# A change to a kernel

A Trainium2 kernel in raw Bass. Each change is traced through the code before it is run; then its result is given, and at the end why.

## The inputs

From the reference program:

~~~python
kernel_name = 'mk_gnn_preln_d4_gnn_r64_153d70'
~~~

The reference program's inputs, by name, type and shape:

~~~text
x: float32 [50000, 128]
src: int32 [12500]
dst: int32 [12500]
edge_attr_128: float32 [12500, 128]
edge_weight: float32 [12500]
L0_gnn_W1: float32 [128, 128]
L0_gnn_b1: float32 [128]
L0_gnn_W2: float32 [128, 128]
L0_gnn_b2: float32 [128]
L0_gnn_W3: float32 [128, 128]
L0_gnn_b3: float32 [128]
L0_gnn_Wl: float32 [128, 128]
L0_gnn_bl: float32 [128]
L1_gnn_eps: float32 [1]
L1_gnn_W1: float32 [128, 256]
L1_gnn_b1: float32 [256]
L1_gnn_gamma1: float32 [256]
L1_gnn_beta1: float32 [256]
L1_gnn_W2: float32 [256, 128]
L1_gnn_b2: float32 [128]
L1_gnn_gamma2: float32 [128]
L1_gnn_beta2: float32 [128]
L2_gnn_W_h_weight: float32 [128, 128]
L2_gnn_W_h_bias: float32 [128]
L3_gnn_W1: float32 [128, 128]
L3_gnn_b1: float32 [128]
L3_gnn_W2: float32 [128, 128]
L3_gnn_b2: float32 [128]
~~~

## The kernel

This version passes the check below. Parts that the changes do not touch are left out, as marked.

~~~python
import concourse.bass as bass
from concourse import mybir
from contextlib import ExitStack
import collections
import itertools
import numpy as np
F32 = mybir.dt.float32
BF16 = mybir.dt.bfloat16
I32 = mybir.dt.int32
ALU = mybir.AluOpType
AF = mybir.ActivationFunctionType
P = 128
# ... lines 13 to 17 left out
SUB = (4, 3)
IT = NT // sum(SUB)
# ... lines 20 to 32 left out
assert NT % sum(SUB) == 0 and DG % 2 == 0 and GROUPS % 2 == 0
def build(nc, x, src, dst, attr, ew, W01, b01, W02, b02, W03, b03, W0l, b0l, eps1, W11, b11, ga1, be1,
# ... lines 35 to 48 left out
    def sems(name, n):
        return [sem(f"{name}{i}") for i in range(n)]
# ... lines 51 to 66 left out
    def group_rows(table, g):
        return table[bass.ds(g * GR, GR), :].rearrange("(p j) d -> p j d", j=4)
    def edge_rows(table, base, tile, nt):
        return table[bass.ds(tile * P + base, nt * P), :].rearrange("(t p) d -> p t d", p=P)
    def first_tile(i, b):
        return i * sum(SUB) + b * SUB[0]
# ... lines 73 to 78 left out
    msg_tab = [dram(f"msg_tab{k}", (2 * RR, D)) for k in range(4)]
    step_tab = [dram(f"step_tab{k}", (2 * RR, D)) for k in range(2)]
    last_tab = dram("last_tab", (2 * RR, D))
    x1_tab = dram("x1_tab", (GROUPS * GR, D))
    hin_tab = dram("hin_tab", (GROUPS * GR, D))
    y2_tab = dram("y2_tab", (GROUPS, P, 512))
    E0, S0 = DR, DR + RR
    keep = sb(top, "keep", [P, EP], BF16)
    RS = sb(top, "RS", [P, NT, D])
    ident = sb(top, "ident", [P, P])
    ones3 = sb(top, "ones3", [3, P], BF16)
    neghalf = sb(top, "neghalf", [P, 2])
    lneps = sb(top, "lneps", [P, 1])
    epsc = sb(top, "epsc", [P, 2])
    wht, w31, w32 = (sb(top, n, [P, D]) for n in ("wht", "w31", "w32"))
    w11 = sb(top, "w11", [P, 2 * D])
    w12 = sb(top, "w12", [P, 2, D])
    col = sb(top, "col", [P, 12])
    C_B01, C_B02, C_B31, C_B12, C_GA2, C_BE2, C_B11, C_GA1, C_BE1 = 0, 1, 2, 3, 4, 5, 6, 8, 10
    rbh = sb(top, "rbh", [P, D])
    split_x1 = sb(top, "split_x1", [3, 512], BF16)
    split_out = sb(top, "split_out", [3, 512], BF16)
    split_r6 = sb(top, "split_r6", [3, 512], BF16)
    inv_cnt = sb(top, "inv_cnt", [P, NT])
    uu = sb(top, "uu", [P, NT])
    end_i = sb(top, "end_i", [P, NT], I32)
    row_i = sb(top, "row_i", [P, NT], I32)
    gram = sb(top, "gram", [P, 130])
    bn1 = sb(top, "bn1", [P, 4])
    bn2 = sb(top, "bn2", [P, 2])
    G = [sb(top, f"h_G{b}", [P, 4, D]) for b in range(2)]
    M = [sb(top, f"h_M{b}", [P, 4, D]) for b in range(2)]
    T = [sb(top, f"h_T{b}", [P, 4 * P]) for b in range(2)]
    Z = [sb(top, f"h_Z{b}", [P, 4, D]) for b in range(2)]
    PH = [ps(top, f"h_P{b}") for b in range(2)]
    GR_ = [G, M]
    h_got, h_msg, h_turn = [sems(f"h_got{u}_", 2) for u in range(2)], sem("h_msg"), sem("h_turn")
    h_sum, h_prod, h_z, h_out = sem("h_sum"), sem("h_prod"), sem("h_z"), sem("h_out")
    h_ld, h_st, h_mid = sems("h_ld", 2), sems("h_st", 2), sem("h_mid")
    HN = 2 * IT
    PLAIN = 4
    class Norm:
        def __init__(self, ctx, tag, widths, on_act=None):
            self.widths, self.on_act = widths if callable(widths) else lambda j: widths, on_act
            n = 8 if callable(widths) else 4 + widths[1]
            self.st, self.mv = sb(ctx, f"{tag}_st", [P, n, 6]), sb(ctx, f"{tag}_mv", [P, n, 2])
            self.sd, self.r0, self.rs, self.nm = (sb(ctx, f"{tag}_{k}", [P, n]) for k in ("sd", "r0", "rs", "nm"))
            self.stats, self.moments, self.std = sem(f"{tag}_stats"), sem(f"{tag}_moments"), sem(f"{tag}_std")
            self.rstd0, self.rstd = sem(f"{tag}_rstd0"), sem(f"{tag}_rstd")
            self.shifted = sem(f"{tag}_shifted") if on_act else None
            self.normed = sem(f"{tag}_normed")
        def n(self, j):
            return 4 + self.widths(j)[1]
        def dve_stats(self, dve, j, b, rows):
            if b == 0:
                after(dve, self.moments, j)
            for k in range(self.widths(j)[b]):
                last = nc.vector.bn_stats(self.st[:, 4 * b + k, :], rows[:, k, :])
            if b == 1:
                last.then_inc(self.stats, 1)
        def dve_moments(self, dve, j):
            wait_apart(dve, (self.stats, j + 1),
                       *([(self.shifted, j)] if self.on_act else []),
                       *([] if self.on_act == "all" else [(self.normed, 2 * j)]))
            for k in range(self.n(j)):
                last = nc.vector.bn_aggr(self.mv[:, k, :], self.st[:, k, :])
            last.then_inc(self.moments, 1)
        def act_std(self, act, j):
            act.wait_ge(self.moments, j + 1)
            after(act, self.rstd, j)
            nc.scalar.activation(self.sd[:, 0:self.n(j)], self.mv[:, 0:self.n(j), 1], AF.Sqrt, bias=lneps[:, 0:1]).then_inc(self.std, 1)
        def dve_rstd(self, dve, j, mask=None, masked=None):
            dve.wait_ge(self.std, j + 1)
            after(dve, self.normed, 2 * j)
            n = self.n(j)
            if mask is not None:
                nc.vector.reciprocal(self.r0[:, 0:n], self.sd[:, 0:n]).then_inc(self.rstd0, 1)
                dve.wait_ge(self.rstd0, (j if masked is None else masked) + 1)
                nc.vector.tensor_tensor(self.rs[:, 0:n], self.r0[:, 0:n], mask, ALU.mult).then_inc(self.rstd, 1)
            else:
                nc.vector.reciprocal(self.rs[:, 0:n], self.sd[:, 0:n]).then_inc(self.rstd, 1)
            if self.on_act:
                dve.wait_ge(self.rstd, j + 1)
                nc.vector.scalar_tensor_tensor(self.nm[:, 0:n], self.mv[:, 0:n, 0], -1.0, self.rs[:, 0:n],
                                               ALU.mult, ALU.mult).then_inc(self.shifted, 1)
        def dve_apply(self, dve, j, b, rows, normed):
            dve.wait_ge(self.rstd, j + 1)
            for k in range(self.widths(j)[b]):
                c = 4 * b + k
                last = nc.vector.tensor_scalar(normed[:, k, :], rows[:, k, :], self.mv[:, c, 0:1], self.rs[:, c:c + 1],
                                               ALU.subtract, ALU.mult)
            last.then_inc(self.normed, 1)
        def act_apply(self, act, j, b, rows, normed):
            act.wait_ge(self.shifted, j + 1)
            for k in range(self.widths(j)[b]):
                c = 4 * b + k
                last = nc.scalar.activation(normed[:, k, :], rows[:, k, :], AF.Relu, scale=self.rs[:, c:c + 1],
                                            bias=self.nm[:, c:c + 1])
            last.then_inc(self.normed, 1)
    def peeled(eng, n, body):
        body(0)
        with eng.Fori(1, n) as i:
            body(i)
    def peeled2(eng, n, body):
        body(0, 0, 0)
        body(1, 0, 1)
        with eng.Fori(1, n // 2) as k:
            for u in range(2):
                body(2 * k + u, k, u)
    class Hop:
        def __init__(self, h, kind, table, W=None, scale=None, bias=None, store=None):
            self.h, self.kind, self.table, self.W, self.scale, self.bias, self.store = h, kind, table, W, scale, bias, store
        def at(self, i, b):
            return self.h * HN + 2 * i + b, (self.h - 1) * IT + i, first_tile(i, b), SUB[b]
        def pool_gather(self, pool, i, b):
# ... lines 194 to 201 stand in the diff
                    self.pool_gather(pool, i, b)
        def dve_messages(self, dve, i, b, features=None, features_in=None, own=None):
            n, use, t, nt = self.at(i, b)
            rows = GR_[i % 2][b]
            if self.kind == "own":
                weights, ends = own
                after(dve, h_turn, n - 3)
                for j in range(nt):
                    last = nc.vector.scalar_tensor_tensor(rows[:, j, :], RS[:, t + j, :], weights[:, t + j:t + j + 1], ends[b][:, j, :],
                                                          ALU.mult, ALU.add)
            else:
                dve.wait_ge(h_got[i % 2][b], (use // 2 + 1) * (16 * nt))
            if self.kind == "gcn":
                for j in range(nt):
                    last = nc.vector.scalar_tensor_tensor(rows[:, j, :], rows[:, j, :], wE[:, t + j:t + j + 1], RS[:, t + j, :],
                                                          ALU.mult, ALU.add)
            if self.kind == "mean":
                dve.wait_ge(features_in[b], 16 * (i + 1))
                nc.vector.tensor_tensor(rows[:, 0:nt, :], rows[:, 0:nt, :], features[b][:, 0:nt, :], ALU.add).then_inc(h_mid, 1)
                dve.wait_ge(h_mid, 2 * i + b + 1)
                dve.wait_ge(m_v, 2 * i + b + 1)
                last = nc.vector.tensor_tensor(rows[:, 0:nt, :], rows[:, 0:nt, :], RS[:, t:t + nt, :], ALU.add)
            last.then_inc(h_msg, 1)
        def pe_turn(self, pe, i, b):
            n, use, t, nt = self.at(i, b)
            pe.wait_ge(h_msg, n + 1)
            after(pe, h_z, n - 1)
            for j in range(nt):
                last = nc.tensor.transpose(PH[b][:, j * P:(j + 1) * P], GR_[i % 2][b][:, j, :], ident[:, :])
            last.then_inc(h_turn, 1)
        def dve_sum(self, dve, i, b):
            n, use, t, nt = self.at(i, b)
            dve.wait_ge(h_turn, n + 1)
            after(dve, h_sum, n)
            after(dve, h_prod, n - 1)
            w = SUB[1 - b] * P
            nc.vector.tensor_tensor_scan(T[b][:, 0:nt * P], keep[:, bass.ds(t * P, nt * P)], PH[b][:, 0:nt * P],
                                         T[1 - b][:, w - 1:w], ALU.mult, ALU.add).then_inc(h_sum, 1)
        def pe_prod(self, pe, i, b):
            n, use, t, nt = self.at(i, b)
# ... lines 242 to 249 left out
        def dve_affine(self, dve, i, b):
            n, use, t, nt = self.at(i, b)
            dve.wait_ge(h_prod, n + 1)
            after(dve, h_out, n - 1)
            for j in range(nt):
                last = nc.vector.scalar_tensor_tensor(Z[b][:, j, :], PH[b][:, j * P:(j + 1) * P], self.scale[:, bass.ds(t + j, 1)],
# ... lines 256 to 298 left out
    RING = 3
    def is_e(s):
        return chain[s] == "E"
    def width(s):
        return SUB if is_e(s) else (4, 4)
# ... lines 304 to 309 left out
    def x_need(s, b):
        used = [r for r in range(s % RING, s + 1, RING) if is_e(r) == is_e(s)]
        return len(used) * 16 * (SUB[b] if is_e(s) else 1)
# ... lines 313 to 345 left out
    X = [two(f"XR{k}_", [P, 4, D]) for k in range(RING)]
# ... lines 347 to 358 left out
    sn, mn = Norm(ctx, "s_ln", SUB, on_act="all"), Norm(ctx, "m_ln", SUB, on_act="all")
# ... lines 360 to 374 left out
    slots_set, slot_got, row_set = sem("slots_set"), sems("slot_got", 4), sem("row_set")
    free_dve, free_pe, terms_set, rows_st = sem("free_dve"), sem("free_pe"), sem("terms_set"), sem("rows_st")
    x_in, x_got = [sems(f"x_in{k}", 2) for k in range(RING)], [sems(f"x_got{k}", 2) for k in range(RING)]
# ... lines 378 to 380 left out
    x1_st, hin_st = sems("x1_st", 2), sems("hin_st", 2)
    back1, back2, r1_set, r2_set, r1_st, r2_st = (sem("h1_back"), sem("h2_back"), sem("r1_set"), sem("r2_set"), sems("r1_st", 2),
                                                  sems("r2_st", 2))
    xd_got, xd_st, xd_ld, wd_set, m_x1_st, m_h_st, m_v = ([sems(f"xd_got{k}", 2) for k in range(2)], [sems(f"xd_st{k}", 2) for k in range(2)], sems("xd_ld", 4),
                                                                 sem("wd_set"), sems("m_x1_st", 4), sems("m_h_st", 2),
                                                                 sem("m_v"))
    feat_in, feat_pad, mh_st, mh_ones = sems("feat_in", 2), sem("feat_pad"), sems("mh_st", 2), sem("mh_ones")
# ... lines 388 to 397 left out
    with nc.Block() as block:
        @block.sync
        def _(sp):
# ... lines 401 to 416 left out
            def hin_store(s, b):
                sp.wait_ge(ln2.normed, 2 * s + b + 1)
                if is_e(s):
                    i, nt = number(s), SUB[b]
# ... lines 421 to 428 left out
            def e_rows(s, table, rows, ready, done):
                i = number(s)
                for b, nt in enumerate(SUB):
                    sp.wait_ge(ready, 2 * i + b + 1)
                    sp.dma_start(edge_rows(table, 0, first_tile(i, b), nt), rows[b][:, 0:nt, 0:D]).then_inc(done[b], 16)
            def step(s):
# ... lines 435 to 439 left out
                for b in range(2):
                    sp.wait_ge(x1, 2 * s + b + 1)
                    x_load(s + RING, b)
                    if is_e(s):
                        i, nt = number(s), SUB[b]
# ... lines 445 to 449 left out
            def xd_load(i):
                for b, nt in enumerate(SUB):
# ... lines 452 to 456 left out
                    else:
                        sp.wait_ge(h_out, hops[2].at(i - 2, b)[0] + 1)
                    sp.dma_start(XD[u][b][:, 0:nt, :], edge_rows(xd_tab, 0, first_tile(i, b), nt)).then_inc(xd_ld[2 * u + b], 16)
            def features(i):
                for b, nt in enumerate(SUB):
                    n, use, t, nt = mean.at(i, b)
# ... lines 463 to 472 left out
            def m_store(i):
                for b, nt in enumerate(SUB):
                    sp.wait_ge(mn.normed, 2 * i + b + 1)
                    sp.dma_start(edge_rows(msg_tab[3], RR, first_tile(i, b), nt), HR[b][:, 0:nt, :]).then_inc(m_h_st[b], 16)
            def raw_store(i):
                for b, nt in enumerate(SUB):
                    sp.wait_ge(xd_got[i % 2][b], 16 * nt * (i // 2 + 1))
                    sp.dma_start(edge_rows(xd_tab, 0, first_tile(i, b), nt), XD[i % 2][b][:, 0:nt, :]).then_inc(xd_st[i % 2][b], 16)
            def it_stores(hop, i):
# ... lines 482 to 485 left out
                for b in range(2):
                    n, use, t, nt = hop.at(i, b)
# ... lines 488 to 490 left out
                    elif hop.h == 2:
# ... lines 492 to 547 left out
        def _(pool):
# ... lines 549 to 579 left out
            for i in range(IT):
                s = E_STEP[i]
                for b, nt in enumerate(SUB):
                    t = first_tile(i, b)
                    after(pool, x1, 2 * (s - RING) + b + 1)
                    for j in range(nt):
                        pool.indirect_dma_start(out=X[s % RING][b][:, j, :], out_offset=None, in_=x[:, :],
                                                in_offset=bass.IndirectOffsetOnAxis(ap=src_i[:, t + j:t + j + 1], axis=0)).then_inc(x_got[s % RING][b], 16)
# ... lines 588 to 592 left out
                if i:
                    pool.wait_ge(x_got[s % RING][1], x_need(s, 1))
                    for t in itertools.islice(scatters, NT if i == IT - 1 else 8):
                        after(pool, slots_set, 16 * (t - t % 4))
                        pool.indirect_dma_start(out=node_tab[:, :], out_offset=bass.IndirectOffsetOnAxis(ap=end_i[:, t:t + 1], axis=0),
                                                in_=own_v[:, t, :], in_offset=None, bounds_check=N - 1, oob_is_err=False).then_inc(slots_set, 16)
            def raw(i):
                for b, nt in enumerate(SUB):
# ... lines 601 to 603 left out
                    if b == 1:
                        pool.wait_ge(xd_got[i % 2][0], 16 * SUB[0] * (i // 2 + 1))
                    for j in range(nt):
                        pool.indirect_dma_start(out=XD[i % 2][b][:, j, :], out_offset=None, in_=x[:, :],
                                                in_offset=bass.IndirectOffsetOnAxis(ap=dst_i[:, t + j:t + j + 1], axis=0)).then_inc(xd_got[i % 2][b], 16)
# ... lines 609 to 611 left out
            for i in range(IT):
                after(pool, wd_set, i - 3)
                pool.wait_ge(xd_got[i % 2][1], 16 * SUB[1] * (i // 2 + 1))
                for t in range(first_tile(i, 0), first_tile(i + 1, 0)):
                    if t == first_tile(i, 1):
                        pool.wait_ge(slot_got[i % 4], 16 * (sum(SUB) * (i // 4) + SUB[0]))
                    pool.indirect_dma_start(out=src_v[:, t, :], out_offset=None, in_=node_tab[:, :],
                                            in_offset=bass.IndirectOffsetOnAxis(ap=src_i[:, t:t + 1], axis=0)).then_inc(slot_got[i % 4], 16)
                pool.wait_ge(slot_got[i % 4], 16 * sum(SUB) * (i // 4 + 1))
# ... lines 621 to 637 left out
        def _(pe):
# ... lines 639 to 677 left out
            def back(s, b, which):
                i, nt = number(s), SUB[b]
# ... lines 680 to 704 left out
            def gram_mean(i):
                for b, nt in enumerate(SUB):
                    n = mean.at(i, b)[0]
# ... lines 708 to 729 left out
            for k, sl in enumerate(slots):
# ... lines 731 to 759 left out
                if is_e(s):
                    for b in range(2):
                        back(s, b, 0)
# ... lines 763 to 768 left out
                if is_e(s):
                    for b in range(2):
                        back(s, b, 1)
# ... lines 772 to 779 left out
        def _(act):
# ... lines 781 to 828 left out
            def h(s, b, which):
                dst_h, c, ready, done, used, back = ((H1, C_B01, m1, e1, m2, back1), (H2, C_B02, m2, e2, m3, back2))[which]
# ... lines 831 to 833 left out
                if s and is_e(s - 1):
                    act.wait_ge(back, 2 * number(s - 1) + b + 1)
# ... lines 836 to 840 left out
            def r1_rows(s, b):
                i, nt = number(s), SUB[b]
# ... lines 843 to 855 left out
            def m_scaled(i):
                for b, nt in enumerate(SUB):
# ... lines 858 to 863 left out
            def it_rows(hop, i):
                for b in range(2):
                    n, use, t, nt = hop.at(i, b)
# ... lines 867 to 871 left out
                    elif hop.h == 3:
# ... lines 873 to 932 left out
        def _(dve):
# ... lines 934 to 1037 left out
            def free_counts(k):
# ... lines 1039 to 1041 left out
                elif k == 1:
# ... lines 1043 to 1045 left out
                elif k == 2:
# ... lines 1047 to 1076 left out
            def r2_rows(s):
                i = number(s)
                for b, nt in enumerate(SUB):
# ... lines 1080 to 1082 left out
            def s_moments(i):
                for b, nt in enumerate(SUB):
# ... lines 1085 to 1102 left out
            def x1_ends(hop, i):
                for b in range(2):
                    n, use, t, nt = hop.at(i, b)
# ... lines 1106 to 1108 left out
            def m_moments(i):
                for b in range(2):
                    dve.wait_ge(h_out, hops[2].at(i, b)[0] + 1)
# ... lines 1112 to 1115 left out
            def rows_of():
# ... lines 1117 to 1120 left out
                nc.vector.tensor_tensor(row_i[:, :], t3[:, :], e_f[:, :], ALU.add).then_inc(row_set, 1)
# ... lines 1122 to 1126 left out
            for k, sl in enumerate(slots):
                s = sl.step
                first, second = (sl.its + (None, None))[:2]
# ... lines 1130 to 1137 left out
                if first:
                    messages(*first, 0)
                if s:
                    rstd2(s - 1)
                if first:
                    messages(*first, 1)
# ... lines 1144 to 1208 left out
    with nc.Block() as block:
        @block.scalar
        def _(act):
            nc.scalar.activation(gram2[:, :], PG[:, 0:PG_S + D + 1], AF.Copy, scale=1.0 / N).then_inc(g_cp, 1)
        @block.gpsimd
        def _(pool):
# ... lines 1215 to 1218 left out
        def _(pe):
# ... lines 1220 to 1232 left out
        def _(dve):
# ... lines 1234 to 1267 left out
    b_in, b_turn, b_ht, b_p1, b_z, b_p2, b_y, b_rec, b_st = (sems("b_in", 2), sem("b_turn"), sem("b_ht"), sems("b_p1_", 2),
                                                            sems("b_z_", 2), sem("b_p2"), sem("b_y"), sem("b_rec"), sems("b_st", 2))
    BPAIRS = GROUPS // 2
    BT, BQ2 = PH, [PG, PB1]
    with nc.Block() as block:
        @block.sync
        def _(sp):
            def load(j, ends=(False, False)):
                for b in range(2):
                    after(sp, b_turn, 2 * j + b - 1)
                    if ends[b]:
                        rows = hin_tab[bass.ds((2 * j + b) * GR, GR), :].rearrange("(k p) d -> p k d", p=P)
# ... lines 1280 to 1282 left out
            def store(j):
                for b in range(2):
                    sp.wait_ge(b_y, 2 * j + b + 1)
                    sp.dma_start(y2_tab[bass.ds(2 * j + b, 1), :, :].rearrange("o p r -> p (o r)"), Y[b][:, :]).then_inc(b_st[b], 16)
# ... lines 1287 to 1302 left out
        def _(pe):
# ... lines 1304 to 1338 left out
        def _(act):
# ... lines 1340 to 1361 left out
        def _(dve):
            def it(j):
                for b in range(2):
# ... lines 1365 to 1370 left out
                    nc.vector.bn_stats(rec[:, bass.ds(q, 1), :].rearrange("p o s -> p (o s)"), Y[b][:, :]).then_inc(b_rec, 1)
            peeled(dve, BPAIRS, it)
    end(ctx2)
    with nc.Block() as block:
        @block.vector
        def _(dve):
# ... lines 1377 to 1400 left out
        def _(pool):
# ... lines 1402 to 1428 left out
    Slot3 = collections.namedtuple("Slot3", "pair its")
    slots, left = [Slot3(j, ()) for j in range(D0)], collections.deque(range(D0, NJ))
    LAST_PAIRS = IT // 2 - 3
    for w in range(STEPS):
        slots.append(Slot3(left.popleft(), ()))
        for i in range(0, IT, 2):
            with_pair = w < STEPS - 1 or i // 2 < LAST_PAIRS
            slots.append(Slot3(left.popleft() if with_pair else None, (w * IT + i, w * IT + i + 1)))
    F_SLOT = len(slots)
    slots.append(Slot3(left.popleft(), ()))
    for i in range(0, IT, 2):
        slots.append(Slot3(left.popleft() if left else None, (STEPS * IT + i, STEPS * IT + i + 1)))
    assert not left and slots[-1].pair is None
    LASTW, F0 = (STEPS - 1) * IT, STEPS * IT
    FIRST_FREE = 2 * (sum(sl.pair is not None for sl in slots if sl.its and sl.its[0] >= F0) + 1) + 2
    def hop_at(i, b):
        return 2 * i + b, first_tile(i % IT, b), SUB[b]
    XS = sb(ctx, "XS", [P, NT, D])
    CR = 24
    LH = sb(ctx, "l_LH", [P, 2 * IT * P], BF16)
    VB = sb(ctx, "l_VB", [2 * CR, STEPS, 512], BF16)
    DU = [LH[:, :].bitcast(F32)[:, u * sum(SUB) * P:(u + 1) * sum(SUB) * P] for u in range(2)]
    ZR = [Z, [sb(ctx, f"l_Z{b}", [P, 4, D]) for b in range(2)]]
    ring = lambda n: [[sb(ctx, f"l_{n}{r}{b}", [P, 4, D]) for b in range(2)] for r in range(2)]
    Y, X1, X2, NR = ring("Y"), ring("X1"), ring("X2"), ring("NR")
    HT, O = ([sb(ctx, f"l_{n}{b}", [P, 4, D]) for b in range(2)] for n in ("HT", "O"))
    XB = [[ps(ctx, f"l_XB{r}{b}") for b in range(2)] for r in range(2)]
    PC = [ps(ctx, f"l_PC{b}") for b in range(2)]
    N_BLOCKS, BLOCKS_A_SLOT = 16 + 4 * sum(SUB), 2
    assert D0 * BLOCKS_A_SLOT >= N_BLOCKS
    def turned_in(j, b):
        return XB[j % 2][b] if is_d(j) else (PC, PH)[j % 2][b]
    ln1 = Norm(ctx, "l_ln1", lambda j: (width(j, 0), width(j, 1)), on_act="all")
    ln2 = Norm(ctx, "l_ln2", lambda j: (4, 4), on_act="all")
    pn = Norm(ctx, "p_ln", SUB, on_act="all")
    y_in, x1_in = ([sems(f"{n}{r}_", 2) for r in range(2)] for n in ("y_in", "x1_in"))
    z_set, turned, x2_set, x3_sum, turned2, h_set, p1_set, tanh_set, p2_set, o_set, x3_set = (sem(n) for n in (
        "z_set", "turned", "x2_set", "x3_sum", "turned2", "ht_set", "p1_set", "tanh_set", "p2_set", "o_set", "x3_set"))
    normed2 = sems("normed2_", 2)
    o_st, s_st, r_st = sems("o_st", 2), sems("s_st", 2), [sems(f"r_st{r}_", 2) for r in range(2)]
    blocks_zero, blocks_in, du_in = sem("blocks_zero"), sem("blocks_in"), sems("du_in", 2)
    wk_got = [sems(f"wk_got{u}_", 2) for u in range(2)]
    wk_turn, wk_sum, wk_prod, wk_z, wk_out, wk_st, l_st = (sem("wk_turn"), sem("wk_sum"), sem("wk_prod"), sem("wk_z"), sem("wk_out"),
                                                      sems("wk_st", 2), sems("l_st", 2))
    x3s_set, f_msg, f_th, f_prod, f_o, scattered = (sem("x3s_set"), sem("f_msg"), sem("f_th"), sem("f_prod"), sem("f_o"),
                                                    sems("scattered", 2))
    def r_stores(j, b):
        return sum(32 for p in range(j) if p % 2 == j % 2 and kind(p, b) == "E")
    def o_stores(j, b):
        return 16 * no2(j, b)
    def rows2(j, b):
        return X2[j % 2][b] if full(j, b) else _Rows(XS, 4 * group(j, b))
    with nc.Block() as block:
        @block.sync
        def _(sp):
            def load_y(j):
                if j < NJ:
                    for b in range(2):
                        g = group(j, b) + {"D": 0, "E": DG, "S": DG + RG}[kind(j, b)]
                        after(sp, turned, 2 * (j - 2) + b + 1)
                        sp.dma_start(Y[j % 2][b][:, :, :].rearrange("p t d -> p (t d)"),
                                     y2_tab[g:g + 1, :, :].rearrange("o p r -> p (o r)")).then_inc(y_in[j % 2][b], 16)
            def load_x1(j):
                if j < NJ:
                    for b in range(2):
                        g = group(j, b)
                        after(sp, x2_set, 2 * (j - 2) + b + 1)
                        rows = {"D": lambda: group_rows(x1_tab, g), "E": lambda: group_rows(x1_tab, DG + g),
                                "S": lambda: edge_rows(x1_tab, S0, 4 * g, 4)}[kind(j, b)]()
                        sp.dma_start(X1[j % 2][b][:, :, :], rows).then_inc(x1_in[j % 2][b], 16)
            def store_r(j):
                for b in range(2):
                    g = group(j, b)
                    sp.wait_ge(ln1.normed, 2 * j + b + 1)
                    if kind(j, b) == "S":
                        n = width(j, b)
                        sp.dma_start(edge_rows(step_tab[0], RR, 4 * g, n), RS[:, 4 * g:4 * g + n, :]).then_inc(s_st[b], 16)
                    else:
                        for table in step_tab:
                            sp.dma_start(group_rows(table, g), NR[j % 2][b][:, :, :]).then_inc(r_st[j % 2][b], 16)
            def store_e(j):
                for b in range(2):
# ... lines 1511 to 1521 left out
            def block_loads():
                for typ in range(2):
                    for k in range(4):
                        for p in range(2):
                            r = typ * CR + 6 * k + 3 * p
                            yield VB[r:r + 3, :, k * P:(k + 1) * P], terms_d[typ, :, :, :]
                            for b in range(2):
                                if k < SUB[b]:
                                    rows = counts_d[2 * typ + p, :, :].rearrange("(i s) e -> i s e", s=sum(SUB))[:, first_tile(0, b) + k, :]
                                    yield LH[r:r + 3, :].rearrange("r (i h e) -> r i h e", h=2, e=P)[:, :, b, :], rows.partition_broadcast(3)
            def load_factors(i):
                if F0 <= i < F0 + IT:
# ... lines 1534 to 1538 left out
                    sp.dma_start(DU[i % 2], dinv_d[0, t * P:(t + sum(SUB)) * P].partition_broadcast(P)).then_inc(du_in[i % 2], 16)
# ... lines 1540 to 1557 left out
            for place, sl in enumerate(slots):
                j = sl.pair
                if j is not None and j < D0:
                    for to, rows in itertools.islice(blocks, BLOCKS_A_SLOT):
                        sp.wait_ge(blocks_zero, 2)
                        sp.dma_start(to, rows).then_inc(blocks_in, 16)
                if place == F_SLOT:
                    end_store(IT - 1)
                    load_factors(F0)
                    load_factors(F0 + 1)
                if j is not None:
                    if 0 < j <= D0:
                        store_r(j - 1)
                    load_y(j + 2)
                    load_x1(j + 2)
                    if MIX < j <= D0:
                        store_e(j - 1)
                for i in sl.its[:1]:
                    hop_store(i)
                    if i >= F0:
                        load_factors(i + 2)
                    if LASTW < i < F0:
                        end_store(i - LASTW - 1)
                if late is not None:
                    store_out(late)
                for i in sl.its[1:]:
                    hop_store(i)
                    if i >= F0:
                        load_factors(i + 2)
                    if LASTW < i < F0:
                        end_store(i - LASTW - 1)
                late = j if j is not None and is_d(j) else None
            for b in range(2):
                sp.wait_ge(o_st[b], o_stores(NJ, b))
        @block.gpsimd
        def _(pool):
            def gather(i):
                table = step_tab[i // IT % 2] if i < F0 else last_tab
                for b in range(2):
# ... lines 1597 to 1602 stand in the diff
                for b in range(2):
                    n, t, nt = hop_at(i, b)
                    pool.wait_ge(f_o, 2 * i + b + 1)
                    for k in range(nt):
                        pool.indirect_dma_start(out=out[:, :], out_offset=bass.IndirectOffsetOnAxis(ap=end_i[:, t + k:t + k + 1], axis=0),
                                                in_=XS[:, t + k, :], in_offset=None, bounds_check=N - 1,
                                                oob_is_err=False).then_inc(scattered[b], 16)
            nc.gpsimd.memset(LH[:, :], 0.0).then_inc(blocks_zero, 1)
            nc.gpsimd.memset(VB[:, :, :], 0.0).then_inc(blocks_zero, 1)
            for b in range(2):
                pool.wait_ge(s_st[b], 16 * (SP_N + b))
                for r in range(2):
                    pool.wait_ge(r_st[r][b], r_stores(D0 + (D0 + r) % 2, b))
            for w in range(STEPS + 1):
                for b in range(2):
                    if 0 < w < STEPS:
                        pool.wait_ge(wk_st[b], 16 * IT * w)
                    if w == STEPS:
                        pool.wait_ge(l_st[b], 16 * IT)
                        pool.wait_ge(o_st[b], o_stores(D0, b))
                for i in range(IT):
                    gather(w * IT + i)
                    if w == STEPS and i >= FIRST_FREE:
                        if i == FIRST_FREE:
                            for b in range(2):
                                pool.wait_ge(o_st[b], o_stores(NJ, b))
                        scatter(i - FIRST_FREE)
            for i in range(IT - FIRST_FREE, IT):
                scatter(i)
            for b, nt in enumerate(SUB):
                pool.wait_ge(scattered[b], 16 * nt * IT)
        @block.tensor
        def _(pe):
            pc_user = [(x2_set, 2 * (D0 - 1 - (D0 - 1) % 2) + b + 1) for b in range(2)]
            ph_user = [(x2_set, 2 * (D0 - 2 + (D0 - 1) % 2) + b + 1) for b in range(2)]
            def turn(j):
                for b in range(2):
                    q = 2 * j + b
                    pe.wait_ge(z_set, q + 1)
                    if is_d(j - 2):
                        pe.wait_ge(o_set, 2 * (j - 2 - D0) + b + 1)
                    elif is_d(j):
# ... lines 1645 to 1647 left out
                    for k in range(4):
                        last = nc.tensor.transpose(turned_in(j, b)[:, k * P:(k + 1) * P], Y[j % 2][b][:, k, :], ident[:, :])
                    last.then_inc(turned, 1)
            def x3(j):
                for b in range(2):
                    if full(j, b):
                        r = j % 2
                        pe.wait_ge(ln1.normed, 2 * j + b + 1)
                        if not is_d(j) and full(j - 2, b):
                            pe.wait_ge(normed2[b], no2(j - 2, b) + 1)
                        nc.tensor.matmul(XB[r][b][:, :], ones3[:, :], split_r6[:, :], start=True, stop=False)
                        if not is_d(j):
                            nc.tensor.matmul(XB[r][b][:, :], ident[:, :], X2[r][b][:, :, :].rearrange("p t d -> p (t d)"), start=False, stop=False)
                        nc.tensor.matmul(XB[r][b][:, :], ident[:, :], NR[r][b][:, :, :].rearrange("p t d -> p (t d)"), start=False,
                                         stop=True).then_inc(x3_sum, 1)
            def turn2(j):
                for b in range(2):
                    pe.wait_ge(normed2[b], no2(j, b) + 1)
                    pe.wait_ge(*pc_user[b])
                    for k in range(4):
                        last = nc.tensor.transpose(PC[b][:, k * P:(k + 1) * P], NR[j % 2][b][:, k, :], ident[:, :])
                    last.then_inc(turned2, 1)
            def prod(j):
                for b in range(2):
                    n = 2 * (j - D0) + b
                    pe.wait_ge(h_set, n + 1)
                    nc.tensor.matmul(PC[b][:, :], w31[:, :], HT[b][:, :, :].rearrange("p t d -> p (t d)"), start=True, stop=True).then_inc(p1_set, 1)
            def rows(j):
                for b in range(2):
                    n = 2 * (j - D0) + b
                    pe.wait_ge(tanh_set, n + 1)
                    pc_user[b] = (tanh_set, n + 1)
                    nc.tensor.matmul(XB[j % 2][b][:, :], ones3[:, :], split_out[:, :], start=True, stop=False)
                    for k in range(4):
                        last = nc.tensor.matmul(XB[j % 2][b][:, k * P:(k + 1) * P], HT[b][:, k, :], w32[:, :], start=False, stop=(k == 3))
                    last.then_inc(p2_set, 1)
            def hop_turn(i):
                for b in range(2):
                    n, t, nt = hop_at(i, b)
                    got = GR_[i % 2][b]
                    if i < F0:
                        pe.wait_ge(wk_got[i % 2][b], (i // 2 + 1) * 16 * nt)
                    else:
                        pe.wait_ge(f_msg, n - 2 * F0 + 1)
                    pe.wait_ge(*((wk_z, n - 1) if i else ph_user[b]))
                    for k in range(nt):
                        last = nc.tensor.transpose(PH[b][:, k * P:(k + 1) * P], got[:, k, :], ident[:, :])
                    last.then_inc(wk_turn, 1)
            def hop_prod(i):
                for b in range(2):
                    n, t, nt = hop_at(i, b)
                    pe.wait_ge(wk_sum, n + 1)
                    if i < F0:
                        w, h = i // IT, 2 * (i % IT) + b
                        rows = CR if w == 0 else 2 * CR
                        if i == 0:
                            pe.wait_ge(blocks_in, 16 * N_BLOCKS)
                        nc.tensor.matmul(PH[b][:, 0:nt * P], LH[0:rows, h * P:(h + 1) * P], VB[0:rows, w, 0:nt * P], start=True, stop=False)
                        for k in range(nt):
                            last = nc.tensor.matmul(PH[b][:, k * P:(k + 1) * P], T[b][:, k * P:(k + 1) * P], wht[:, :], start=False, stop=(k == nt - 1))
                    else:
                        last = nc.tensor.matmul(PH[b][:, 0:nt * P], w31[:, :], T[b][:, 0:nt * P], start=True, stop=True)
                    last.then_inc(wk_prod, 1)
            def end_prod(i):
                for b in range(2):
                    n, t, nt = hop_at(i, b)
                    pe.wait_ge(f_th, n + 1)
                    pe.wait_ge(*pc_user[b])
                    pc_user[b] = (f_o, n + 1)
                    nc.tensor.matmul(PC[b][:, 0:nt * P], ones3[:, :], split_out[:, 0:nt * P], start=True, stop=False)
                    for k in range(nt):
                        last = nc.tensor.matmul(PC[b][:, k * P:(k + 1) * P], ZR[i % 2][b][:, k, :], w32[:, :], start=False, stop=(k == nt - 1))
                    last.then_inc(f_prod, 1)
            late = None
            for place, sl in enumerate(slots):
                j, its = sl.pair, sl.its
                if j is not None:
                    turn(j)
                if j is not None and MIX < j <= D0:
                    x3(j - 1)
                for i in its[:1]:
                    hop_turn(i)
                if late is not None:
# ... lines 1731 to 1734 left out
                if late is not None:
# ... lines 1736 to 1741 left out
                if j is not None and is_d(j):
# ... lines 1743 to 1745 left out
                late = j if j is not None and is_d(j) else None
# ... lines 1747 to 1749 left out
        def _(act):
# ... lines 1751 to 1804 left out
            for place, sl in enumerate(slots):
# ... lines 1806 to 1809 left out
                if late is not None:
                    h(late)
                behind_edges = j is not None and MIX < j <= D0
                if behind_edges:
                    z(j + 1)
                if j is not None:
# ... lines 1816 to 1820 left out
                if late is not None:
# ... lines 1822 to 1825 left out
                if j is not None:
# ... lines 1827 to 1835 left out
                if j is not None and is_d(j):
# ... lines 1837 to 1840 left out
                if j is not None and is_d(j):
                    norm2(j)
                late = j if j is not None and is_d(j) else None
# ... lines 1844 to 1846 left out
        def _(dve):
            def x2(j):
                for b in range(2):
# ... lines 1850 to 1852 left out
                    if full(j, b):
                        if j >= 2 and is_d(j - 2):
                            dve.wait_ge(o_set, 2 * (j - 2 - D0) + b + 1)
                        elif j >= 2 and full(j - 2, b):
# ... lines 1857 to 1865 left out
                ln1.dve_moments(dve, j)
            def stats2(j):
                j2 = j - MIX
                after(dve, ln2.moments, j2)
                for b in range(2):
                    if full(j, b):
                        dve.wait_ge(x3_sum, no2(j, 0) + no2(j, 1) + (b + 1 if j > MIX else 1))
                    if is_d(j):
                        nc.vector.tensor_tensor(X2[j % 2][b][:, :, :], X2[j % 2][b][:, :, :],
                                                XB[j % 2][b][:, :].rearrange("p (t d) -> p t d", d=D), ALU.add).then_inc(x3_set, 1)
                for b in range(2):
                    if is_d(j):
                        dve.wait_ge(x3_set, 2 * (j - D0) + b + 1)
                    for k in range(4):
                        rows = X2[j % 2][b][:, k, :] if is_d(j) else XB[j % 2][b if full(j, b) else 0][:, k * D:(k + 1) * D]
                        last = nc.vector.bn_stats(ln2.st[:, 4 * b + k, :], rows)
                last.then_inc(ln2.stats, 1)
                wait_apart(dve, (ln2.stats, j2 + 1), (ln2.shifted, j2))
                for k in range(8):
                    last = nc.vector.bn_aggr(ln2.mv[:, k, :], ln2.st[:, k, :])
                last.then_inc(ln2.moments, 1)
            def rows_out(j):
                for b in range(2):
                    r = j % 2
                    dve.wait_ge(p2_set, 2 * (j - D0) + b + 1)
                    dve.wait_ge(o_st[b], o_stores(j, b))
                    nc.vector.tensor_tensor(O[b][:, :, :], X2[r][b][:, :, :], XB[r][b][:, :].rearrange("p (t d) -> p t d", d=D),
                                            ALU.add).then_inc(o_set, 1)
            def rstd2(j):
                j2 = j - MIX
                dve.wait_ge(ln2.std, j2 + 1)
                if j2:
                    for b in range(2):
                        after(dve, normed2[b], no2(j, b))
                nc.vector.reciprocal(ln2.rs[:, :], ln2.sd[:, :]).then_inc(ln2.rstd, 1)
                dve.wait_ge(ln2.rstd, j2 + 1)
                nc.vector.scalar_tensor_tensor(ln2.nm[:, :], ln2.mv[:, :, 0], -1.0, ln2.rs[:, :], ALU.mult, ALU.mult).then_inc(ln2.shifted, 1)
            def messages(i):
                for b in range(2):
                    n, t, nt = hop_at(i, b)
                    dve.wait_ge(wk_got[i % 2][b], (i // 2 + 1) * 16 * nt)
                    dve.wait_ge(pn.normed, n - 2 * F0 + 1)
                    got = GR_[i % 2][b][:, 0:nt, :]
                    nc.vector.tensor_tensor(got, got, RS[:, t:t + nt, :], ALU.add).then_inc(f_msg, 1)
            def sums(i):
                for b in range(2):
                    n, t, nt = hop_at(i, b)
                    dve.wait_ge(wk_turn, n + 1)
                    after(dve, wk_sum, n)
                    after(dve, wk_prod, n - 1)
                    w = SUB[1 - b] * P
                    nc.vector.tensor_tensor_scan(T[b][:, 0:nt * P], keep[:, t * P:(t + nt) * P], PH[b][:, 0:nt * P], T[1 - b][:, w - 1:w],
                                                 ALU.mult, ALU.add).then_inc(wk_sum, 1)
            def affine(i, b):
                n, t, nt = hop_at(i, b)
                dve.wait_ge(wk_prod, n + 1)
                after(dve, wk_out, n - 1)
                nc.vector.tensor_tensor(Z[b][:, 0:nt, :], PH[b][:, 0:nt * P].rearrange("p (t d) -> p t d", d=D),
                                        inv_cnt[:, t:t + nt].unsqueeze(2).broadcast_to([P, nt, D]), ALU.mult).then_inc(wk_z, 1)
            def end_scale(i):
                for b in range(2):
                    n, t, nt = hop_at(i, b)
                    at = b * SUB[0] * P
                    dve.wait_ge(wk_prod, n + 1)
                    dve.wait_ge(du_in[i % 2], 16 * ((i - F0) // 2 + 1))
                    if i < F0 + 2:
                        dve.wait_ge(wk_out, 2 * F0)
                    else:
                        dve.wait_ge(f_prod, n - 2 * F0 - 3)
                    nc.vector.tensor_tensor(ZR[i % 2][b][:, 0:nt, :].rearrange("p t d -> p (t d)"), PH[b][:, 0:nt * P],
                                            DU[i % 2][:, at:at + nt * P], ALU.mult).then_inc(wk_z, 1)
            def update(i):
                for b in range(2):
                    n, t, nt = hop_at(i, b)
                    dve.wait_ge(wk_z, n + 1)
                    nc.vector.scalar_tensor_tensor(RS[:, t:t + nt, :], Z[b][:, 0:nt, :], 0.0, RS[:, t:t + nt, :], ALU.max, ALU.add).then_inc(wk_out, 1)
            def end_stats(i):
                for b in range(2):
                    n, t, nt = hop_at(LASTW + i, b)
                    dve.wait_ge(wk_out, n + 1)
                    nc.vector.tensor_tensor(XS[:, t:t + nt, :], XS[:, t:t + nt, :], RS[:, t:t + nt, :], ALU.add).then_inc(x3s_set, 1)
# ... lines 1947 to 1959 left out
            for place, sl in enumerate(slots):
# ... lines 1961 to 1964 left out
                if j is not None:
# ... lines 1966 to 1974 left out
                if j is not None and j > D0 or j is not None and j <= MIX:
# ... lines 1976 to 1991 left out
                if late is not None:
# ... lines 1993 to 1997 left out
                if j is not None and is_d(j):
# ... lines 1999 to 2006 left out
                if j is not None and is_d(j):
# ... lines 2008 to 2014 left out
                late = j if j is not None and is_d(j) else None
# ... lines 2016 to 2019 left out
class _Rows:
    def __init__(self, array, tile):
        self.array, self.tile = array, tile
    def __getitem__(self, at):
        parts, j, cols = at
        return self.array[parts, bass.ds(self.tile + j, 1), cols].rearrange("p o d -> p (o d)")
# ... lines 2026 to 2041 left out
~~~

## The check

Each version is built for the chip and then run in the instruction-level simulator with its race detector on. The run must end, and the outputs must be finite and agree with the reference within bounds. A version can fail by a data race, a semaphore race, a deadlock, NaN or inf, wrong values, a read of memory that it has not written, or a refusal by the build. The simulator fills memory that was never written with NaN and refuses most reads of bytes that still belong to an earlier tile.

## Change 1, to the kernel above

~~~diff
--- before.py
+++ after.py
@@ -194,8 +194,20 @@
             n, use, t, nt = self.at(i, b)
             after(pool, h_turn, n - 3)
             for j in range(nt):
+                got, first, per, back = self.two_before(i, b, j)
+                if got is not None:
+                    pool.wait_ge(got, 16 * (first // 2 * per + back))
                 pool.indirect_dma_start(out=GR_[i % 2][b][:, j, :], out_offset=None, in_=self.table[:, :],
                                         in_offset=bass.IndirectOffsetOnAxis(ap=row_i[:, t + j:t + j + 1], axis=0)).then_inc(h_got[i % 2][b], 16)
+        def two_before(self, i, b, j):
+            n, use, t, nt = self.at(i, b)
+            if j >= 2:
+                return h_got[i % 2][b], use, nt, j - 1
+            if b == 1:
+                return h_got[i % 2][0], use, SUB[0], SUB[0] - 1 + j
+            if i:
+                return h_got[(i - 1) % 2][1], use - 1, SUB[1], SUB[1] - 1 + j
+            return None, 0, 0, 0
         def pool_gathers(self, pool):
             for i in range(IT):
                 for b in range(2):
@@ -1597,6 +1609,12 @@
                     n, t, nt = hop_at(i, b)
                     after(pool, wk_turn, n - 3)
                     for k in range(nt):
+                        if k >= 2:
+                            pool.wait_ge(wk_got[i % 2][b], 16 * (i // 2 * nt + k - 1))
+                        elif b == 1:
+                            pool.wait_ge(wk_got[i % 2][0], 16 * (i // 2 * SUB[0] + SUB[0] - 1 + k))
+                        elif i:
+                            pool.wait_ge(wk_got[(i - 1) % 2][1], 16 * ((i - 1) // 2 * SUB[1] + SUB[1] - 1 + k))
                         pool.indirect_dma_start(out=GR_[i % 2][b][:, k, :], out_offset=None, in_=table[:, :],
                                                 in_offset=bass.IndirectOffsetOnAxis(ap=row_i[:, t + k:t + k + 1], axis=0)).then_inc(wk_got[i % 2][b], 16)
             def scatter(i):
~~~

### Trace

1. Inventory, in diff order.
 - Hunk 1a, `pool_gather`: before each indirect gather on the Pool queue there is now a wait on an `h_got[..][..]` semaphore. Destinations `GR_[i % 2][b][:, j, :]`, offsets `row_i`, and the increment are unchanged.
 - Hunk 1b: new method `two_before`, returning a semaphore, a use number, a per-use tile count and a tile count inside that use.
 - Hunk 2, `gather(i)` in the last block: the same idea with `wk_got[..][..]`, written inline for k >= 2, b == 1 and i > 0.
 - No new buffer, bank, shape or operand appears.

2. Names and space. `two_before` is a method of `Hop` reached through `self`. It uses `self.at`, `h_got` and `SUB`, all defined in the enclosing `build`. In `gather`, `wk_got`, `n`, `t` and `nt` come from the block and `hop_at`. Nothing is allocated. This closes at once.

3. Does the arithmetic name the intended gather? `at` gives use = (h - 1) * IT + i, and `SUB = (4, 3)`.
 - Hop 1, i = 0, b = 0: use 0, nt 4. j = 0 and 1 return None. j = 2 gives 16 * (0 + 1) = 16; j = 3 gives 32.
 - i = 0, b = 1: j = 0 gives `h_got[0][0]` >= 16 * 3 = 48; j = 1 gives 64; j = 2 gives `h_got[0][1]` >= 16.
 - i = 1, b = 0: j = 0 gives `h_got[0][1]`, first = 0, per 3, back 2, so 32; j = 1 gives 48; j = 2 gives `h_got[1][0]` >= 16.
 - i = 2, b = 0, j = 2: use 2, 16 * (1 * 4 + 1) = 80.
 The slots are walked as `range(0, IT, 2)` with i + 1 paired, so IT is even, and use // 2 counts earlier uses of the same parity across hops. That matches the consumer's `(use // 2 + 1) * (16 * nt)`. The counts name the gather two places earlier.

4. Can a wait hang? Each new wait asks for no more than what has already been issued on the same Pool queue. At i = 0, b = 0, j = 2, gathers 0 and 1 are issued, 32 increments will come, and 16 is asked. At the last tile of a use with b = 1, j = 2, two gathers of `h_got[..][1]` are issued in this use and one is asked. A DMA needs nothing further from Pool once issued. No cycle through these waits exists, so deadlock is closed.

5. Hunk 2 by hand, i running over all walks.
 - i = 0, b = 0: k = 2 waits `wk_got[0][0]` >= 16, k = 3 waits 32.
 - i = 0, b = 1: k = 0 waits `wk_got[0][0]` >= 48, k = 1 waits 64, k = 2 waits `wk_got[0][1]` >= 16.
 - i = 1, b = 0: k = 0 waits `wk_got[0][1]` >= 16 * (0 + 2 + 0) = 32, k = 1 waits 48.
 - A middle trip i = 5, b = 0, k = 3: 16 * (2 * 4 + 2) = 160.
 - The last trip i = F0 + IT - 1 follows the same form.
 Consumers use `(i // 2 + 1) * 16 * nt`, which agrees.

6. Do the new waits disturb the data ordering? Reuse of `GR_` buffers still rests on `after(pool, h_turn, n - 3)` and `after(pool, wk_turn, n - 3)`, which are untouched, and each consumer still waits for the full count of its buffer. Added waits remove no order. A data race and wrong values are closed on these lines.

7. What does each added wait mean while more than one DMA on the semaphore is in flight? Take hop 1, i = 0, b = 0, j = 2. Issued, each with `.then_inc(h_got[0][0], 16)`: gather 0 and gather 1. Nothing separates them, since j = 0 and j = 1 have no wait. The wait is `h_got[0][0]` >= 16.
 The Trainium skill's DMA page states that a SWDGE DMA's 16 comes as one +1 from each of 16 engines finishing independently, and that with two DMAs in flight on one semaphore a threshold for the first can be reached through increments of the second. So 16 can be met by, say, 10 of gather 0 and 6 of gather 1. The set of increments that satisfies this wait is not fixed.

8. Is that closed by order on the queue? Both gathers are issued from Pool in order, but the same page says completion is not ordered among DMAs across the 16 engines, and that placing two on one queue is no substitute for the semaphore. Nothing printed orders gather 1's increments after gather 0 completes. The question stays open against the code.

9. Comparison with the throttles that stood before, by counts.
 - `slot_got[i % 4]` is asked for `sum(SUB) * (i // 4) + SUB[0]` exactly when four gathers of that trip have been issued, so all of them are needed.
 - `xd_got[i % 2][0]` is asked for the whole `16 * SUB[0] * (i // 2 + 1)`.
 - `slots_set` is asked for 16 * (t - t % 4): at t = 4 all four issued are needed; at t = 5 the value 64 was already met before scatter 4 was issued.
 Each asks for all increments outstanding at the time it first blocks. Only the added waits ask for a part: j = 2 asks 16 of 32, j = 3 asks 32 of 48, and b = 1, j = 0 asks 48 of 64.

10. Remaining places. b = 1, j = 1 asks 64 of 64 and is sound. b = 1, j = 2 asks 16 of 32 on `h_got[0][1]` and is again partial. i = 1, b = 0, j = 0 asks 32 of 48. In hunk 2 the same partial thresholds recur on `wk_got`. The protected purpose is only a limit on gathers in flight, so the data outcome does not depend on which increment met the wait; the ambiguity itself remains.

11. Weighing. Hang, data race and value errors are closed in steps 4 and 6. What remains is a wait that increments of two unordered DMAs can meet, present on every schedule from the third gather of the first gathering hop. The forecast is that the race detector reports a semaphore race on `h_got` there, before `wk_got` is reached. The doubt is whether the detector regards DMAs of one Pool queue as finishing in order.

Verdict before the run: it fails with a semaphore race (chance of passing: 23 in 100).

### Result

The version failed with a semaphore race.

~~~text
SemaphoreRace: Pool (I-2912) waits for semaphore $101 h_got0_0 >= 16, which can be met by Pool (I-2906) (incremented it to 16) and also by Pool (I-2909) (incremented it to 32): on hardware the wait may pass after either.
~~~

## Trying a fix

Step 7 found this fault: I-2912 is gather j = 2, and I-2906 and I-2909 are gathers 0 and 1 on h_got0_0. Every blocking wait must count all issued increments, on h_got and, per step 10, on wk_got; counting in pairs still limits flight to two.

~~~diff
--- before.py
+++ after.py
@@ -203,9 +203,9 @@
             n, use, t, nt = self.at(i, b)
             if j >= 2:
-                return h_got[i % 2][b], use, nt, j - 1
+                return h_got[i % 2][b], use, nt, j - j % 2
             if b == 1:
-                return h_got[i % 2][0], use, SUB[0], SUB[0] - 1 + j
+                return h_got[i % 2][0], use, SUB[0], SUB[0]
             if i:
-                return h_got[(i - 1) % 2][1], use - 1, SUB[1], SUB[1] - 1 + j
+                return h_got[(i - 1) % 2][1], use - 1, SUB[1], SUB[1]
             return None, 0, 0, 0
         def pool_gathers(self, pool):
@@ -1611,9 +1611,9 @@
                     for k in range(nt):
                         if k >= 2:
-                            pool.wait_ge(wk_got[i % 2][b], 16 * (i // 2 * nt + k - 1))
+                            pool.wait_ge(wk_got[i % 2][b], 16 * (i // 2 * nt + k - k % 2))
                         elif b == 1:
-                            pool.wait_ge(wk_got[i % 2][0], 16 * (i // 2 * SUB[0] + SUB[0] - 1 + k))
+                            pool.wait_ge(wk_got[i % 2][0], 16 * (i // 2 * SUB[0] + SUB[0]))
                         elif i:
-                            pool.wait_ge(wk_got[(i - 1) % 2][1], 16 * ((i - 1) // 2 * SUB[1] + SUB[1] - 1 + k))
+                            pool.wait_ge(wk_got[(i - 1) % 2][1], 16 * ((i - 1) // 2 * SUB[1] + SUB[1]))
                         pool.indirect_dma_start(out=GR_[i % 2][b][:, k, :], out_offset=None, in_=table[:, :],
                                                 in_offset=bass.IndirectOffsetOnAxis(ap=row_i[:, t + k:t + k + 1], axis=0)).then_inc(wk_got[i % 2][b], 16)
~~~

At j = 2 the wait now asks 32 of 32, at b = 1, j = 0 it asks 64 of 64, and at the next trip 48 of 48. An odd j repeats a count already met, and the gather issued between is ordered after the first wait, as with slots_set. Every count is of gathers already issued, so no wait can hang. The remaining risk is a fault elsewhere that the first message hid; it looks small. Chance of passing: 90 in 100.

The patched version passed the check.

The run confirms that the paired counts remove the race on `h_got` and that the same counts on `wk_got` pass; no run tested either hunk alone, and the patched version was not run on a chip. The patch cures the fault but gives up the sliding overlap, draining each pair first. "limits flight to two" is too wide for the added waits alone: at a later hop's start, `two_before` returns `None` for two gathers, and whether left-out lines hold them there is not shown.

## Why change 1 failed

The message names two DMAs that can each meet the wait, and the Trainium skill's DMA page gives the reason: a DMA's 16 comes from engines finishing independently, so a count below the total of two unordered DMAs that share a semaphore cannot tell which one landed. Before the change, `pool_gather` and `gather` had no such wait, and the printed readers asked for full counts.

On a chip the wait can pass early, but those readers still wait for full counts, so the pacing alone loosens: no data harm follows from the printed lines (not run).

The trace in hindsight. Step 7 decided it, and step 8 shut off queue order as an escape. The recounts hold: 48 of 64 at b = 1, j = 0; 64 of 64 at j = 1; 16 of 32 at j = 2; 32 of 48 at i = 1, j = 0; 160 at i = 5, k = 3. Two steps slip without touching the verdict: step 1 puts a wait before each gather, though `if got is not None` skips j = 0 and 1 at i = 0, b = 0, as steps 3 and 7 say; step 2 has `SUB` defined in `build`, though it is printed at module level. Step 9's `slots_set` comparison rests on `after`, whose definition is left out. The result settles step 11's doubt for this wait: the detector does not treat the increments of these two gathers of one Pool queue on `h_got[0][0]` as ordered. Step 10's same fault on `wk_got` was not reached by the failing run; the patched version does not have it.

To carry over. When a change adds waits that pace DMAs, count at each wait the increments already issued on that semaphore: a threshold below that total can be met by the wrong DMA if one that it does not count is ordered neither after the wait nor after the DMAs that it counts. Waiting for the whole total, or giving each DMA in flight its own semaphore, removes the ambiguity.
